# A change to a kernel

A Trainium2 kernel in raw Bass. Each change is traced through the code before it is run; then its result is given, and at the end why.

## The inputs

From the reference program:

~~~python
kernel_name = 'mk_gps_d1_gnn_r32_6d92fe'
~~~

The reference program's inputs, by name, type and shape:

~~~text
x: float32 [625, 1024]
src: int32 [10000]
dst: int32 [10000]
L0_gnn_W: float32 [4, 1024, 256]
L0_gnn_a_l: float32 [4, 256]
L0_gnn_a_r: float32 [4, 256]
L0_mix_w_qkv: float32 [1024, 3072]
L0_mix_w_o: float32 [1024, 1024]
L0_ffn_weight: float32 [1024, 1024]
L0_ffn_bias: float32 [1024]
~~~

## The kernel

This version passes the check below. Parts that the changes do not touch are left out, as marked.

~~~python
import concourse.bass as bass
from concourse import mybir
from contextlib import ExitStack
def gps_layer(nc, x, edges, a_lr, weights, ffn_weights, bias, out):
    f32, f32r, bf16 = mybir.dt.float32, mybir.dt.float32r, mybir.dt.bfloat16
    f16, i16, i32, fp8 = mybir.dt.float16, mybir.dt.int16, mybir.dt.int32, mybir.dt.float8e4
    ALU, ACT = mybir.AluOpType, mybir.ActivationFunctionType
    AX = mybir.AxisListType
    ds = bass.ds
    N, D = x.shape
    P = 125
    NT = N // P
    KT = D // 128
    HEADS, F = 4, 256
    CH = 512
    DK, PAIR = 64, 128
    NPAIR = D // PAIR
    HP = NPAIR // 2
# ... lines 19 to 22 left out
    SPART = (N + 2) // 3
# ... lines 24 to 27 left out
    TILES = UNITS * UT
# ... lines 29 to 41 left out
    SLOPE, LN_EPS, DEN_EPS = 0.2, 1e-5, 1e-6
    Z_CH, KV_CH = 2, 4
    N1 = N // 2 // 2 * 2
    HALVES = [(slice(0, N1), slice(0, N1)), (slice(N1 - N % 2, N), slice(N1, N))]
# ... lines 46 to 49 left out
    NU = D // CH * KT
    ctx = ExitStack()
    with ctx:
# ... lines 53 to 55 left out
        KVO, CNT, MSK, ELB, GAT = 150592, 154752, 161024, 167296, 172320
        PHI, TERN, TMP, FRAW, IOTA, END = 174752, 184992, 193184, 203424, 207520, 209472
        ctx.enter_context(nc.sbuf_tensor("arena", [128, END], mybir.dt.uint8))
        def at(name, shape, dtype, offset):
            return nc.alloc_sbuf_tensor_at(name, shape, dtype, offset=base + offset)
        def sb(name, shape, dtype=f32):
            return ctx.enter_context(nc.sbuf_tensor(name, shape, dtype))
# ... lines 63 to 65 left out
        z_parts = at("z_parts", [P, 4, NT, CH], f32r, AREA)
        z_hi, z_lo = [z_parts[:, 0], z_parts[:, 3]], [z_parts[:, 1], z_parts[:, 2]]
        k_sb = at("k_sb", [P, NT, CH], f32, AREA + 40960)
        v_sb = at("v_sb", [P, NT, HP, 2, DK + 1], f32, AREA + 51200)
# ... lines 70 to 85 left out
        route_c = at("route_c", [P, RSLOTS, BG, TILES, TWO], f16, AREA + 32256)
        HOME = AREA + 61696
        count_iota = at("count_iota", [128, SPART, TWO], f16, HOME)
        unit_col = at("unit_col", [P, UPAD], i32, HOME + 1696)
        slot_v = at("slot_v", [128, TILES], f16, HOME + 1920)
        slot_f = at("slot_f", [128, 2, TILES], f32, HOME + 2144)
        slot_d = at("slot_d", [128, TILES], f16, HOME + 3008)
        slot_s = at("slot_s", [128, TILES], f16, HOME + 3232)
        alr_first = at("alr_first", [P, 2, 2, F], f32, TERN)
        alr_late, alr_last = at("alr_late", [P, 3, F], f32, HOME), at("alr_last", [P, F], f32, IOTA + 928)
        alr = [[alr_first[:, i // 2, i % 2, :] for i in range(4)], [alr_late[:, i, :] for i in range(3)] + [alr_last[:]]]
        OH_AT = [o + 5376 * i for o in (AREA + 30720, CNT) for i in range(5)]
        onehot_d = [at(f"onehot_d{i}", [128, BG, P, TWO], f16, o) for i, o in enumerate(OH_AT)]
        onehot_s = [at(f"onehot_s{i}", [128, BG, SPART, TWO], f16, o + 2016) for i, o in enumerate(OH_AT)]
        wo_hi = at("wo_hi", [128, KT, D], f32r, AREA)
        wo_lo = at("wo_lo", [128, KT, D], f32r, AREA + 32768)
        w_raw = at("w_raw", [128, QUAD, CH], f32, RAW)
# ... lines 103 to 109 stand in the diff
        q_t = at("q_t", [128, NPAIR, N], f32, CNT)
        score = at("score", [P, 2, N], f32, GAT)
        exp_a = at("exp_a", [P, N], f32, GAT + 5024)
        exp_b = at("exp_b", [P, N], f32, GAT + 7552)
        prob = at("prob", [P, 2, N], f32, GAT + 10080)
        pt_hi = at("pt_hi", [P, NT, P], f32r, GAT + 15104)
        pt_lo = at("pt_lo", [P, NT, P], f32r, GAT + 17632)
        diag = at("diag", [P, 2, NT, P], f32, FRAW)
        junk = [at("junk", [P, ELS, F], f32, AREA + 30720 + 5 * 5376), at("junk_late", [P, ELS, F], f32, FRAW)]
        normed = at("normed", [P, NT, D], f32, RAW)
        norm_t = at("norm_t", [128, KT, N], f32, 20480)
        level = at("level", [128, 2, KT, P], f32, TMP)
        f_raw = at("f_raw", [128, 2, CH], f32, FRAW)
        above = at("above", [128, 2, CH], fp8, IOTA)
        bias_sb = at("bias_sb", [P, D], f32, PHI)
        quant_t = at("quant_t", [128, 2, KT, 128], bf16, PHI + 4096)
        tmp = at("tmp", [P, NT, CH], f32, TMP)
        rows = at("rows", [P, 2, D], f32, TMP)
        ident = sb("ident", [128, 128])
        ones = sb("ones", [128, 128])
        zeros = sb("zeros", [P, CH], f16)
# ... lines 131 to 134 left out
        sm = sb("sm", [P, UPS, 6])
        ssum = sb("ssum", [P, UPS])
        rsum = sb("rsum", [P, UPS])
        den = sb("den", [P, 2, 2 * NPAIR])
        amax = sb("amax", [P, NT])
        extremes = sb("extremes", [P, NT, 6])
        abs_sum = sb("abs_sum", [128, NU + 1])
        scales = sb("scales", [128, 8])
        ps = ctx.enter_context(nc.psum_tensor("ps", [128, 8, 512], f32))
        pt_ps = ps[:, 5:8, :].rearrange("p b (c q) -> p (b c) q", q=128)
        AGG = 7
        def sem(name):
            return ctx.enter_context(nc.semaphore(name))
        edges_in, alr_in, alr_late_in, bias_in = sem("edges_in"), sem("alr_in"), sem("alr_late_in"), sem("bias_in")
        act_hi_in = sem("act_hi_in")
        x_in = [sem(f"x_in{t}") for t in range(NT)]
        raw_in = [sem(f"raw_in{s}") for s in range(QUAD)]
# ... lines 152 to 158 stand in the diff
        oh_ready, oh_used = sem("oh_ready"), sem("oh_used")
        count_done = sem("count_done")
        bank_free = sem("bank_free")
        ln_s, ln_r, ln_std = sem("ln_s"), sem("ln_r"), sem("ln_std")
        row_mid, row_ready, row_t = sem("row_mid"), sem("row_ready"), sem("row_t")
        act_ready = sem("act_ready")
        up = sem("up")
        w_hi_ready, w_ready = sem("w_hi_ready"), sem("w_ready")
        w_lo_z = sem("w_lo_z")
        buckets_in = sem("buckets_in")
        w_used = sem("w_used")
        proj_done = sem("proj_done")
        z_hi_ready, z_used = sem("z_hi_ready"), sem("z_used")
        el = sem("el")
        diag_ready = sem("diag_ready")
        el_ps, el_free = sem("el_ps"), sem("el_free")
        st = sem("st")
# ... lines 176 to 181 left out
        q_done, q_min, q_exp, q_ready = sem("q_done"), sem("q_min"), sem("q_exp"), sem("q_ready")
        ones_v, kv_done, kv_free = sem("ones_v"), sem("kv_done"), sem("kv_free")
        f_abs, fscale, fs_ps = sem("f_abs"), sem("fscale"), sem("fs_ps")
        f_above, f_tern = sem("f_above"), sem("f_tern")
        num_done, at_den, at_rec, attn_ready = sem("num_done"), sem("at_den"), sem("at_rec"), sem("attn_ready")
        attn_t, attn_hi, attn_lo = sem("attn_t"), sem("attn_hi"), sem("attn_lo")
# ... lines 188 to 191 left out
        held, quant, quant_ready = sem("held"), sem("quant"), sem("quant_ready")
        biased, ffn_done, y_ready, stored = sem("biased"), sem("ffn_done"), sem("y_ready"), sem("stored")
        LNB = 11
        KEPT = 3
        PARTS = [(0, CH), (CH, D)]
        LAST_PARTS = [(0, CH), (CH, CH + CH // 2), (CH + CH // 2, D)]
        NUNIT = HEADS * NT
        UNIT_STEPS = [5, 6, 7, 9, 10, 11, 12, 13, 14, 15]
        PHI_UNIT = UNIT_STEPS.index(KT + 1)
        EL_STEP = 1
        def unit(u):
            return u // NT, u % NT
        def row_ps(t, b):
            return ps[:, (5, 3, 1)[t % 3] + b, :].rearrange("p (c q) -> p c q", q=128)[:, :, :P]
        def stream_q(i):
            return RQ + i if i < QUAD else RQ + QUAD + 2 * (i - QUAD) + 1
        def stream_o(i):
# ... lines 209 to 215 stand in the diff
            return 2 * (t % 2) + i
        def norm_bank(t, b):
            return ps[:, 4 + 2 * (t % 2) + b, :].rearrange("p (c q) -> p c q", q=128)[:, :, :P]
        def norm_part(t, b):
            return norm_t[:, 4 * b:4 * b + 4, t * P:(t + 1) * P] if t < KEPT else norm_bank(t, b)
        block = ctx.enter_context(nc.Block())
        @block.sync
        def _(sp):
            CUTS = [(0, P // 16 * 16), (P // 16 * 16, P)]
            for lo, hi in CUTS:
                sp.dma_start(edge_i[lo:hi, :, :], edges.rearrange("a (p t) -> p a t", p=P)[lo:hi, :, :])\
                  .then_inc(edges_in, 16)
            for t in range(NT):
                if t == NT - 1:
                    for s in range(QUAD):
                        sp.dma_start(w_raw[:, s, :], weights[s]).then_inc(raw_in[s], 16)
                for lo, hi in CUTS:
                    sp.dma_start(x_sb[lo:hi, t, :], x[t * P + lo:t * P + hi, :]).then_inc(x_in[t], 16)
            def load_quad(q, z=False):
                for s in range(QUAD):
# ... lines 236 to 239 left out
                    sp.dma_start(w_raw[:, s, :], weights[ds(q * QUAD + s, 1)].rearrange("a p n -> p (a n)"))\
# ... lines 241 to 243 left out
            for lo, hi in CUTS:
                sp.dma_start(alr_first[lo:hi].rearrange("p s a f -> p s (a f)"),
                             bass.AP(a_lr.tensor, 0, [[0, hi - lo], [D, 2], [1, CH]])).then_inc(alr_in, 16)
# ... lines 247 to 256 left out
            with sp.Fori(QA, NSTREAM // QUAD) as q:
                load_quad(q)
                for s in range(2):
                    u = q * 2 + (s + 2 - 2 * QA)
                    sp.wait_ge(f_tern, u - 1)
                    sp.dma_start(f_raw[:, s, :], ffn_weights[ds(u, 1)].rearrange("a p n -> p (a n)"))\
# ... lines 263 to 269 left out
            for t in range(NT):
                for i, (lo, hi) in enumerate(parts_of(t)):
                    sp.wait_ge(y_ready, 2 * t + i + 1)
                    for r0, r1 in CUTS:
                        sp.dma_start(out[t * P + r0:t * P + r1, lo:hi], x_sb[r0:r1, t, lo:hi]).then_inc(stored, 16)
            sp.wait_ge(stored, 2 * 16 * (2 * NT + 1))
        @block.gpsimd
        def _(pool):
            pool.memset(zeros[:], 0.0).then_inc(zeros_in, 1)
            pool.iota(count_iota[:], [[1, SPART], [0, TWO]], base=0, channel_multiplier=0,
                      allow_small_or_imprecise_dtypes=True).then_inc(consts, 1)
            pool.memset(ones[:], 1.0).then_inc(consts, 1)
            pool.memset(ones_h[:], 1.0).then_inc(consts, 1)
            pool.memset(ident[:], 0.0).then_inc(consts, 1)
            pool.wait_ge(consts, 4)
            pool.affine_select(out=ident[:], in_=ident[:], compare_op=ALU.not_equal, fill=1.0, base=0,
                               pattern=[[-1, 128]], channel_multiplier=1).then_inc(consts, 1)
            pool.affine_select(out=below[:], in_=ones_h[:], compare_op=ALU.is_gt, fill=0.0, base=0,
                               pattern=[[1, P]], channel_multiplier=-1).then_inc(consts, 1)
            def lo_unit(s, n):
                pool.wait_ge(w_hi_ready, n + 1)
                pool.tensor_tensor(w_lo[:, s, :], w_raw[:, s, :], w_hi[:, s, :].bitcast(f32),
# ... lines 292 to 298 stand in the diff
                for g in range(2 * KT):
                    if g in UNIT_STEPS:
                        pool.wait_ge(agg_free, j * UPS + (UNIT_STEPS.index(g) + 2))
                    lo_unit(g % QUAD, j * 2 * KT + (ZU + QUAD + g))
            def lo_q(i):
                pool.wait_ge(w_hi_ready, stream_q(i) + 1)
                pool.tensor_tensor(w_lo[:, i % QUAD, :], w_raw[:, stream_q(i) % QUAD, :],
                                   w_hi[:, i % QUAD, :].bitcast(f32), ALU.subtract).then_inc(w_ready, 1)
            def lo_o(i):
                c, k = i // KT, i % KT
                pool.wait_ge(w_hi_ready, stream_o(i) + 1)
                pool.tensor_tensor(wo_lo[:, k, c * CH:(c + 1) * CH], w_raw[:, stream_o(i) % QUAD, :],
                                   wo_hi[:, k, c * CH:(c + 1) * CH].bitcast(f32),
                                   ALU.subtract).then_inc(w_ready, 1)
            for i in range(NU):
                lo_o(i)
                if i + QUAD < NU:
                    lo_q(i + QUAD)
            pool.wait_ge(bias_in, 2 * 16)
            for t in range(NT):
# ... lines 319 to 321 left out
                for lo in range(0, D, D // 4):
                    sl = slice(lo, lo + D // 4)
                    pool.tensor_tensor(x_sb[:, t, sl], x_sb[:, t, sl], bias_sb[:, sl], ALU.add).then_inc(biased, 1)
        @block.scalar
        def _(act):
            def hi_unit(slot):
                act.activation(w_hi[:, slot, :], w_raw[:, slot, :], ACT.Copy).then_inc(w_hi_ready, 1)
            def row(t):
# ... lines 330 to 332 left out
                act.activation(rows[:, t % 2, :], x_sb[:, t, :], ACT.Identity, bias=ln[:, t, 8:9], scale=ln[:, t, 6:7])\
# ... lines 334 to 381 left out
            for k in range(KT - 1):
# ... lines 383 to 386 left out
                elif k in (QUAD, QUAD + 1):
                    abs_of(2 * k)
                    abs_of(2 * k + 1)
            for nt in range(NT):
                act.wait_ge(proj_done, nt + 1)
                act.wait_ge(z_used, nt + 1)
                act.activation(tmp[:, nt, :], ps[:P, nt, :], ACT.Copy).then_inc(bank_free, 1)
# ... lines 394 to 404 left out
            for nt in range(NT):
                act.wait_ge(proj_done, NT + (nt + 1))
                act.activation(z_late[:, nt, :], ps[:P, nt, :], ACT.Copy).then_inc(bank_free, 1)
            step_split(1, KT - 1, 4)
            act.wait_ge(count_done, 8)
            for nt in range(NT):
                act.activation(counts[:, nt, :2 * SPART], ps[:P, nt, :2 * SPART], ACT.Copy).then_inc(count_out, 1)
            for b in range(3):
                n = min(2, NT - 2 * b)
                act.activation(counts[:, 2 * b:2 * b + n, 2 * SPART:],
                               ps[:P, NT + b, :n * SPART].rearrange("p (n s) -> p n s", s=SPART)[:, :, :N - 2 * SPART],
                               ACT.Copy).then_inc(count_out, 1)
            act.dma_start(alr_late[:, :2, :], bass.AP(a_lr.tensor, CH, [[0, P], [F, 2], [1, F]])).then_inc(alr_late_in, 16)
            act.dma_start(alr_late[:, 2, :], bass.AP(a_lr.tensor, D + CH, [[0, P], [1, F]])).then_inc(alr_late_in, 16)
            split_z(1, z_late)
            def copy_k(j):
                for nt in range(NT):
                    act.wait_ge(proj_done, (j * 2 + Z_CH) * NT + (nt + 1))
                    act.wait_ge(k_ready, j * NT + (nt + 1))
                    act.activation(tmp[:, nt, :], ps[:P, nt, :], ACT.Copy).then_inc(bank_free, 1)
# ... lines 425 to 434 left out
            with act.Fori(0, 2) as j:
                for g in range(2 * KT):
# ... lines 437 to 451 left out
                    elif g == 2 * KT - 1:
                        for nt in range(NT):
# ... lines 454 to 456 left out
                            act.activation(v_sb[:, nt, :, :, 0:DK],
                                           ps[:P, nt, :].rearrange("p (r h f) -> p r h f", h=2, f=DK),
# ... lines 459 to 463 left out
            def hi_at(dst, pos):
                act.wait_ge(raw_in[pos % QUAD], 16 * (pos // QUAD + 1))
                act.activation(dst, w_raw[:, pos % QUAD, :], ACT.Copy).then_inc(w_hi_ready, 1)
# ... lines 467 to 473 left out
            def exp_q(r):
                for h, (_, kept) in enumerate(HALVES):
                    act.wait_ge(q_min, 2 * r + h + 1)
                    act.activation(q_t[:, r, kept], q_t[:, r, kept], ACT.Exp).then_inc(q_exp, 1)
            def attn_hi_part(t, b):
                act.wait_ge(attn_t, 2 * t + b + 1)
                act.activation(act_hi[:, 4 * b:4 * b + 4, t * P:(t + 1) * P],
                               ps[:, 4 + b, :].rearrange("p (c q) -> p c q", q=128)[:, :, :P],
# ... lines 482 to 484 left out
            for i in range(NU):
                hi_at(wo_hi[:, i % KT, i // KT * CH:(i // KT + 1) * CH], stream_o(i))
# ... lines 487 to 494 left out
            def second_rows(t):
                act.wait_ge(ln_b, LNB * t + LNB)
                for h in range(2):
                    half = slice(h * CH, (h + 1) * CH)
# ... lines 499 to 526 left out
        def _(dve):
            def rstd_step(i, c, signal, n, stride=1):
                if i > 0:
                    dve.wait_ge(signal, n + stride * (i - 1) + 1)
                if i == 0:
                    dve.reciprocal(c[:, 2:3], c[:, 1:2]).then_inc(signal, 1)
                elif i == 1:
                    dve.tensor_scalar(c[:, 3:4], c[:, 2:3], c[:, 0:1], c[:, 2:3],
                                      ALU.mult, ALU.mult).then_inc(signal, 1)
                elif i == 2:
# ... lines 537 to 540 left out
            def buckets():
# ... lines 542 to 561 left out
                dve.tensor_tensor(member.rearrange("p (b e) -> p b e", e=ET), bucket_iota[:],
                                  edge_c.rearrange("p (o e) -> p o e", o=1).broadcast_to([P, NB, ET]),
# ... lines 564 to 579 left out
            def places():
                before, total = ps[:P, 7, :NB], ps[:P, 7, NB:2 * NB]
# ... lines 582 to 596 left out
                dve.tensor_tensor(place[:], upto[:, 1:].rearrange("p (b e) -> p b e", e=ET),
                                  bucket[:, 6, :].rearrange("p (b o) -> p b o", o=1).broadcast_to([P, NB, ET]),
# ... lines 599 to 610 left out
            def unit_columns():
                u = [unit_t[:, i, :] for i in range(4)]
                dve.tensor_tensor(unit_b[:], bucket[:, 2, :].rearrange("p (o b) -> p o b", o=1).broadcast_to([P, UPAD, NB]),
                                  count_iota[:P, :UPAD, 0:1].broadcast_to([P, UPAD, NB]), ALU.is_le).then_inc(ranked, 1)
# ... lines 615 to 625 left out
            def route_onehots(i):
# ... lines 627 to 629 left out
                def of(t, n):
                    return t[:, BATCH * i:BATCH * (i + 1)].rearrange("p (g o t) -> p g o t", o=1, t=TWO).broadcast_to([P, BG, n, TWO])
                def counted(n):
                    return count_iota[:P, :n, :].rearrange("p (o n) t -> p o n t", o=1).broadcast_to([P, BG, n, TWO])
# ... lines 634 to 637 left out
            def decode():
                dve.wait_ge(route_used, NROUTE)
                dve.tensor_copy(slot_v[:], ps[:, 7, :TILES]).then_inc(slots, 1)
# ... lines 641 to 649 left out
            def count_onehots(i):
# ... lines 651 to 653 left out
                def of(t, n):
                    return t[:, BATCH * i:BATCH * i + TWO * g].rearrange("p (g o t) -> p g o t", o=1, t=TWO).broadcast_to([128, g, n, TWO])
                def counted(n):
                    return count_iota[:, :n, :].rearrange("p (o n) t -> p o n t", o=1).broadcast_to([128, g, n, TWO])
                dve.tensor_tensor(onehot_d[slot][:, :g], counted(P), of(slot_d, P), ALU.is_equal).then_inc(oh_ready, 1)
                dve.tensor_tensor(onehot_s[slot][:, :g], counted(SPART), of(slot_s, SPART), ALU.is_equal).then_inc(oh_ready, 1)
            def statistics(t):
                dve.wait_ge(x_in[t], 2 * 16)
                for h in range(2):
                    dve.bn_stats(bn[:, h, :], x_sb[:, t, h * CH:(h + 1) * CH]).then_inc(ln_s, 1)
# ... lines 664 to 674 left out
            def split_lo(t):
                for b in range(2):
                    sl = (slice(None), slice(4 * b, 4 * b + 4), slice(t * P, (t + 1) * P))
# ... lines 678 to 726 left out
            def z_dots(c, nt, heads=(0, 1)):
                src = (tmp, z_late)[c]
                for a in heads:
                    for side in range(2):
# ... lines 731 to 734 left out
                        dve.scalar_tensor_tensor(
                            out=junk[c][:, 2 * a + side, :], in0=src[:, nt, a * F:(a + 1) * F], scalar=1.0,
# ... lines 737 to 743 left out
            def diagonals(j):
                for a in range(2):
# ... lines 746 to 748 left out
                    dve.tensor_tensor(diag[:, a, :, :],
                                      ident[:P, :P].rearrange("p (a q) -> p a q", a=1).broadcast_to([P, NT, P]),
                                      elr[:, :, col:col + 1].broadcast_to([P, NT, P]), ALU.mult).then_inc(diag_ready, 1)
            def scale_of():
                dve.wait_ge(fs_ps, 1)
                dve.tensor_scalar(scales[:, 0:1], ps[:, 7, 0:1], 1.0 / (D * D), None, ALU.mult).then_inc(fscale, 1)
# ... lines 755 to 791 left out
            dve.memset(v_sb[:, :, :, :, DK:DK + 1], 1.0).then_inc(ones_v, 1)
# ... lines 793 to 800 left out
            def scores(u, j):
# ... lines 802 to 805 left out
                dve.tensor_scalar(er, elr[:, dt, ds(j * 2 + (HEADS + a), 1)], 0.0, None, ALU.add).then_inc(st, 1)
# ... lines 807 to 833 left out
            def add_gat(u, j):
# ... lines 835 to 838 left out
                dve.reciprocal(rsum[:, u:u + 1], rsum[:, u:u + 1]).then_inc(rs, 1)
                dve.wait_ge(rs, un * 2 + 2)
                dve.wait_ge(agg_done, un + 2)
                cols = ds(j * 2 * F + a * F, F)
                dve.scalar_tensor_tensor(x_sb[:, dt, cols], ps[:P, AGG, :F], rsum[:, u:u + 1],
                                         x_sb[:, dt, cols], ALU.mult, ALU.add).then_inc(agg_free, 1)
            for j in range(2):
# ... lines 846 to 856 left out
                for u in range(UPS):
                    if u == PHI_UNIT:
                        for nt in range(NT):
                            phi_min(j, nt)
                    take(u, j)
                    if u + 2 < UPS:
                        scores(u + 2, j)
                    if u + 1 < UPS:
                        probs(u + 1, j)
                    if PHI_UNIT <= u < PHI_UNIT + NT:
                        phi_end(j, u - PHI_UNIT)
                    elif j == 0:
                        nt, a = late.pop(0)
                        z_dots(1, nt, [a])
                    add_gat(u, j)
                if j == 0:
                    for nt, a in late:
                        z_dots(1, nt, [a])
                    dve.wait_ge(el, Z_CH * NT * ELS + 1)
# ... lines 876 to 888 stand in the diff
                if u >= 2:
                    dve.wait_ge(f_tern, u - 1)
                dve.tensor_scalar(above[:, b, :], f_raw[:, b, :], scales[:, 1:2], None, ALU.is_gt,
                                  saturate=False).then_inc(f_above, 1)
                dve.wait_ge(f_above, u + 1)
# ... lines 894 to 920 stand in the diff
                dve.tensor_tensor(act_lo[sl], ps[:, 4 + b, :].rearrange("p (c q) -> p c q", q=128)[:, :, :P],
                                  act_hi[sl].bitcast(f32), ALU.subtract).then_inc(attn_lo, 1)
            def q_ps(r, h):
                cols, kept = HALVES[h]
                return ps[:, 2 * (r % 2) + h, kept.start - cols.start:kept.stop - cols.start]
            for r in range(NPAIR):
# ... lines 927 to 935 stand in the diff
                                      ALU.min).then_inc(q_min, 1)
                for h, (_, kept) in enumerate(HALVES):
                    dve.wait_ge(q_exp, 2 * r + h + 1)
                    dve.scalar_tensor_tensor(q_t[:, r, kept], q_ps(r, h), 1.0,
                                             q_t[:, r, kept], ALU.add, ALU.max).then_inc(q_ready, 1)
                if r < NPAIR - 1:
                    ternary(2 * r)
                    ternary(2 * r + 1)
            def minimum(t, i):
                lo, hi = parts_of(t)[i]
                dve.tensor_reduce(extremes[:, t, 2 * i + 1:2 * i + 2], x_sb[:, t, lo:hi], axis=AX.X,
                                  op=ALU.min).then_inc(x1, 1)
            def second_ln(t):
                parts = parts_of(t)
                n, c = LNB * t, ln[:, t, :]
                piece = min(hi - lo for lo, hi in parts)
                for i, (lo, hi) in enumerate(parts):
                    p = 2 * t + i
                    dve.wait_ge(wo_done, p + 1)
                    dve.tensor_tensor_reduce(out=x_sb[:, t, lo:hi], in0=ps[:P, part_bank(t, i), :hi - lo],
# ... lines 956 to 959 left out
                    for at_ in range(lo, hi, piece):
                        last = dve.bn_stats(bn[:, at_ // piece, :], x_sb[:, t, at_:at_ + piece])
                        last.then_inc(x1 if at_ + piece == hi else ln_p, 1)
                    if i + 1 < len(parts):
                        minimum(t, i)
                np_ = len(parts)
# ... lines 966 to 974 left out
                dve.wait_ge(ln_std, NT + t + 1)
                rstd_step(0, c, ln_b, n + 3, 2)
                dve.wait_ge(x1, 3 * (2 * t + np_))
                dve.tensor_scalar(extremes[:, t, :2 * np_], extremes[:, t, :2 * np_], c[:, 7:8], None,
                                  ALU.add).then_inc(ln_b, 1)
                rstd_step(1, c, ln_b, n + 3, 2)
                dve.wait_ge(ln_b, n + 5)
                dve.tensor_reduce(c[:, 8:9], extremes[:, t, :2 * np_], axis=AX.X, op=ALU.max,
                                  apply_absolute_value=True).then_inc(ln_b, 1)
                rstd_step(2, c, ln_b, n + 3, 2)
                dve.wait_ge(ln_b, n + 8)
                rstd_step(3, c, ln_b, n + 3, 2)
                dve.wait_ge(ln_b, n + 9)
                if t == 0:
                    dve.tensor_tensor(amax[:, 0:1], c[:, 8:9], c[:, 6:7], ALU.mult).then_inc(ln_b, 1)
                else:
# ... lines 991 to 1001 stand in the diff
                        ternary(2 * NPAIR - 2 + t)
                second_ln(t)
            dve.wait_ge(gm_ps, 1)
            dve.reduce_max(scales[:, 6:7], ps[:, 3, :P], axis=AX.X).then_inc(gm, 1)
            dve.wait_ge(gm, 1)
            dve.reciprocal(scales[:, 4:5], scales[:, 6:7]).then_inc(gm, 1)
            dve.wait_ge(gm, 2)
            dve.tensor_scalar(scales[:, 7:8], scales[:, 4:5], 127.0, None, ALU.mult).then_inc(gm, 1)
            dve.wait_ge(gm, 3)
            def quantise(t):
                for step, b in [(0, 0), (1, 0), (0, 1), (1, 1)] if t == 0 else [(0, 0), (0, 1), (1, 0), (1, 1)]:
                    part = level[:, t % 2, 4 * b:4 * b + 4, :]
                    if step == 0:
                        if t < KEPT:
                            dve.wait_ge(norm_out, 2 * t + b + 1)
                        else:
                            dve.wait_ge(norm_ps, 2 * t + b + 1)
                        dve.tensor_scalar(part, norm_part(t, b), scales[:, 7:8], 127.0,
                                          ALU.mult, ALU.min).then_inc(held, 1)
                    else:
                        dve.wait_ge(held, 2 * t + b + 1)
                        dve.tensor_scalar(part, part, -128.0, MAGIC, ALU.max, ALU.add).then_inc(quant, 1)
            def finish(t):
                dve.wait_ge(biased, 4 * (t + 1))
                for i, (lo, hi) in enumerate(parts_of(t)):
                    dve.wait_ge(ffn_done, 2 * t + i + 1)
                    dve.scalar_tensor_tensor(x_sb[:, t, lo:hi], ps[:P, part_bank(t, i), :hi - lo],
# ... lines 1029 to 1043 left out
        def _(pe):
            def three_pass(dst, a, b, first, last):
                pe.matmul(dst, a[0], b[0], start=first, stop=False)
                pe.matmul(dst, a[0], b[1], start=False, stop=False)
                return pe.matmul(dst, a[1], b[0], start=False, stop=last)
            def keep_clock(n, bank=5):
                for _ in range(n):
                    pe.matmul(ps[:P, bank, :], zeros[:, :P], zeros[:], start=True, stop=True)
            def row_transposes(t):
                pe.wait_ge(row_ready, t + 1)
                for b in range(2):
                    if t >= 3:
                        pe.wait_ge(act_ready, 2 * (t - 3) + b + 1)
                    for c in range(4):
                        last = pe.transpose(row_ps(t, b)[:, c, :],
                                            rows[:, t % 2, (4 * b + c) * 128:(4 * b + c + 1) * 128], ident[:P, :P])
                    last.then_inc(row_t, 1)
            def route(i):
                slot = i % RSLOTS
                pe.wait_ge(routes, 3 * i + 3)
                for j in range(BATCH):
                    g, t = j // TWO, j % TWO
                    last = pe.matmul(ps[:, 7, :TILES], route_p[:, slot, g, :, t], route_c[:, slot, g, :, t],
                                     start=i == 0 and j == 0, stop=i == NROUTE - 1 and j == BATCH - 1)
                last.then_inc(route_used, 1)
# ... lines 1069 to 1076 left out
            def first_steps(nt):
# ... lines 1078 to 1080 left out
                rws = slice(nt * P, (nt + 1) * P)
                for k in range(QUAD):
                    last = three_pass(ps[:P, nt, :], (act_hi[:, k, rws], act_lo[:, k, rws]),
                                      (w_hi[:, k, :], w_lo[:, k, :]), k == 0, False)
                    if nt == NT - 1:
                        last.then_inc(w_used, 1)
# ... lines 1087 to 1092 left out
            pe.matmul(ps[:P, 7, :NB], below[:], row_tot[:], start=True, stop=True)
            pe.matmul(ps[:P, 7, NB:2 * NB], ones_h[:], row_tot[:], start=True, stop=True).then_inc(totals, 1)
            for nt in range(2, NT):
                first_steps(nt)
            def step(ci, k, unit_no, slot):
# ... lines 1098 to 1101 left out
                for nt in range(NT):
# ... lines 1103 to 1106 left out
                    rws = slice(nt * P, (nt + 1) * P)
                    last = three_pass(ps[:P, nt, :], (act_hi[:, k, rws], act_lo[:, k, rws]),
                                      (w_hi[:, slot, :], w_lo[:, slot, :]), k == 0, k == KT - 1)
                    if k == KT - 1:
                        last.then_inc(proj_done, 1)
                if k < KT - 1:
                    last.then_inc(w_used, 1)
# ... lines 1114 to 1118 left out
            for k in range(KT):
# ... lines 1120 to 1123 left out
                elif k == 1:
                    pe.wait_ge(cols_ready, 1)
                elif k == KT - 2:
                    pe.wait_ge(fscale, 1)
                    pe.wait_ge(slots, 1)
                    pe.matmul(ps[:, 7, 0:1], ones[:], abs_sum[:, NU:NU + 1], start=True, stop=True).then_inc(fs_ps, 1)
                if k > 0:
                    unit_at += load_units(k - 1)
            flat = ps[:P].rearrange("p b n -> p (b n)")
            for b in (5, 6, 7, 0, 1, 2, 3, 4):
                if b == 7:
                    pe.wait_ge(fscale, 2)
                elif b < NT:
                    pe.wait_ge(bank_free, NT + b + 1)
                pe.matmul(ps[:P, b, :2 * SPART], zeros[:, :P], zeros[:, :2 * SPART], start=True, stop=False)
            for u in range(UNITS):
                if u % ULOAD == 0 and u // ULOAD >= KT - 1:
                    unit_at += load_units(u // ULOAD)
                for i in range(u * UT, (u + 1) * UT):
# ... lines 1143 to 1145 left out
                    last = pe.matmul(flat[:, ds(unit_at[u], SPART)], onehot_d[slot][:, g, :, t], onehot_s[slot][:, g, :, t],
                                     start=False, stop=False)
                    if i % BATCH == BATCH - 1:
                        last.then_inc(oh_used, 1)
                unit_at[u] = None
            for b in range(8):
                pe.matmul(ps[:P, b, :2], zeros[:, :P], zeros[:, :2], start=False, stop=True).then_inc(count_done, 1)
            pe.sem_inc(kv_done, 1)
            pe.sem_inc(agg_done, 1)
            pe.sem_inc(agg_free, 1)
            pe.sem_inc(kv_free, 1)
            with pe.Fori(0, 2) as j:
                for g in range(2 * KT):
                    u = UNIT_STEPS.index(g) if g in UNIT_STEPS else None
                    if u is not None:
                        a, dt = unit(u)
                        un = j * UPS + u
                        pe.wait_ge(pr, un * 2 + 3)
                        for s in range(NT):
                            last = pe.transpose(pt_ps[:P, s, :P], prob[:, u % 2, s * P:(s + 1) * P], ident[:P, :P])
                        last.then_inc(pt_done, 1)
                    ci = j * 2 + (Z_CH + g // KT)
                    step(ci, g % KT, ci * KT + (g % KT + 1), g % QUAD)
                    if g == EL_STEP:
                        pe.wait_ge(count_out, 8)
# ... lines 1171 to 1177 stand in the diff
                            for s in range(NT):
                                last = pe.matmul(pt_ps[:P, a * NT + s, :P], ones[:P, :P], diag[:, a, s, :],
                                                 start=True, stop=True)
                            last.then_inc(el_ps, 1)
                    if u is not None:
                        pe.wait_ge(pt_ready, un + 1)
                        pe.wait_ge(agg_free, un + 1)
                        for s in range(NT):
                            high, low = [z_parts[:, i, s, a * F:(a + 1) * F].rearrange("p o f -> p (o f)")
                                         for i in (ds(j * 3, 1), ds(j + 1, 1))]
                            last = three_pass(ps[:P, AGG, :F], (pt_hi[:, s, :], pt_lo[:, s, :]),
                                              (high, low), s == 0, s == NT - 1)
                        last.then_inc(agg_done, 1)
                pe.wait_ge(bank_free, (j * 2 + (Z_CH + 1)) * NT + NT)
                pe.wait_ge(k_ready, j * NT + 2 * NT)
                for b in range(2):
                    for r in range(2):
                        pr_ = 2 * b + r
                        for nt in range(NT):
                            for h in range(2):
                                col = pr_ * PAIR + h * DK
                                last = pe.matmul(ps[h * DK:(h + 1) * DK, 5 + b, r * (DK + 1):(r + 1) * (DK + 1)],
# ... lines 1200 to 1221 stand in the diff
                    last = pe.transpose(ps[:, 4 + b, c * 128:c * 128 + P],
                                        rows[:, t % 2, (4 * b + c) * 128:(4 * b + c + 1) * 128], ident[:P, :P])
                last.then_inc(attn_t, 1)
            for i in range(NU):
                r, slot = i // 2, i % QUAD
                pe.wait_ge(w_ready, stream_q(i) + 1)
                for c in range(4):
                    k = 4 * (i % 2) + c
                    blk = slice(c * 128, (c + 1) * 128)
                    for h, (cols, _) in enumerate(HALVES):
                        if k == 0 and r >= 2:
                            pe.wait_ge(q_ready, 2 * (r - 2) + h + 1)
                        last = three_pass(ps[:, 2 * (r % 2) + h, :cols.stop - cols.start],
                                          (w_hi[:, slot, blk], w_lo[:, slot, blk]),
                                          (act_hi[:, k, cols], act_lo[:, k, cols]), k == 0, k == KT - 1)
                        if k == KT - 1:
                            last.then_inc(q_done, 1)
# ... lines 1239 to 1245 stand in the diff
                    numerator(0, 1)
                elif i == 14:
                    attn_transposes(0, 0)
            def product(t, i, k0, k1):
                lo, hi = parts_of(t)[i]
                for k in range(k0, k1):
                    if t == 0:
                        pe.wait_ge(w_ready, stream_o(lo // CH * KT + k) + 1)
                    if k % 4 == 0:
                        pe.wait_ge(attn_lo, 2 * t + k // 4 + 1)
                    if k == 0:
                        if t < 2:
                            pe.wait_ge(q_ready, 2 * NPAIR - 2 + 2 * t)
                        else:
                            pe.wait_ge(x1, 3 * (2 * (t - 2) + i % 2) + 1 if i < 2 else 3 * 2 * (t - 1) + 1)
                    rws = slice(t * P, (t + 1) * P)
                    last = three_pass(ps[:P, part_bank(t, i), :hi - lo], (act_hi[:, k, rws], act_lo[:, k, rws]),
                                      (wo_hi[:, k, lo:hi], wo_lo[:, k, lo:hi]), k == 0, k == KT - 1)
                if k1 == KT:
                    last.then_inc(wo_done, 1)
            H, T2 = KT // 2, KT - 2
            product(0, 0, 0, 2)
            numerator(0, 2)
            product(0, 0, 2, H)
# ... lines 1270 to 1278 stand in the diff
            attn_transposes(1, 1)
# ... lines 1280 to 1287 stand in the diff
                    for b in range(2):
                        attn_transposes(t + 1, b)
                product(t, 1, H, KT)
            product(NT - 1, 2, 0, KT)
            def norm_transposes(t):
                for b in range(2):
                    pe.wait_ge(normed_in, 2 * t + b + 1)
                    if t >= 2:
                        pe.wait_ge(norm_out, 2 * (t - 2) + b + 1)
                    for c in range(4):
                        last = pe.transpose(norm_bank(t, b)[:, c, :],
                                            normed[:, t, (4 * b + c) * 128:(4 * b + c + 1) * 128], ident[:P, :P])
                    last.then_inc(norm_ps, 1)
            norm_transposes(0)
            norm_transposes(1)
            pe.wait_ge(x1, 3 * 2 * (NT - 1) + 1)
            keep_clock(6, 0)
            pe.wait_ge(ln_b, LNB * NT - 1)
            pe.matmul(ps[:, 3, :P], amax[:, NT - 1:NT].broadcast_to([P, 128]), ident[:P, :P],
# ... lines 1307 to 1310 left out
            def ffn(t, i, k0, k1):
# ... lines 1312 to 1314 left out
                for k in range(k0, k1):
                    if k % H == 0:
                        pe.wait_ge(quant_ready, 2 * t + k // H + 1)
                    last = pe.matmul(ps[:P, part_bank(t, i), :hi - lo], quant_t[:, t % 2, k, :P],
                                     tern[:, k, lo:hi], start=k == 0, stop=k == KT - 1)
                if k1 == KT:
                    last.then_inc(ffn_done, 1)
# ... lines 1322 to 1334 left out
def _units(w):
    rows, cols = w.shape
    return w.reshape(rows // 128, 128, cols // 512, 512).transpose(2, 0, 1, 3).reshape(-1, 128, 512)
def _lay_out(src, dst, W, a_l, a_r, w_qkv, w_o, weight):
# ... lines 1339 to 1347 left out
    for i in range(len(o)):
        mixed.append(o[i:i + 1])
        if i + first < len(q):
            mixed.append(q[i + first:i + first + 1])
    weights = np.concatenate([z, k[:h], v[:h], k[h:], v[h:], *mixed])
    return {
        "edges": np.stack([src, dst]),
# ... lines 1355 to 1358 left out
def kernel(x, src, dst, L0_gnn_W, L0_gnn_a_l, L0_gnn_a_r, L0_mix_w_qkv, L0_mix_w_o, L0_ffn_weight, L0_ffn_bias):
# ... lines 1360 to 1363 left out
    arrays.update(_lay_out(*(np.asarray(a) for a in (src, dst, L0_gnn_W, L0_gnn_a_l, L0_gnn_a_r,
# ... lines 1365 to 1374 left out
~~~

## The check

Each version is built for the chip and then run in the instruction-level simulator with its race detector on. The run must end, and the outputs must be finite and agree with the reference within bounds. A version can fail by a data race, a semaphore race, a deadlock, NaN or inf, wrong values, a read of memory that it has not written, or a refusal by the build. The simulator fills memory that was never written with NaN and refuses most reads of bytes that still belong to an earlier tile. The race detector takes semaphore waits and drains, with what follows from them, as order. Queue order serves between TensorE's matmuls and transposes, except in the row-tile case below; on another engine it does not order a compute instruction's write after an earlier compute instruction's read, whatever the distance. It also counts as data races, when nothing orders them, two engines on one PSUM bank and 32-partition quadrant, reads included; two matmuls from different row tiles of one tiling mode into one bank and quadrant; and two Pool instructions in which different Q7 cores both read or both write the same 16 partitions, the cores being counted from each operand's start partition. A wait on an engine's compute instruction covers its earlier compute instructions. Most reads of SBUF or PSUM bytes last written under another tensor's name are refused, padding included.

## Change 1, to the kernel above

~~~diff
--- before.py
+++ after.py
@@ -103,7 +103,7 @@
         w_hi = at("w_hi", [128, QUAD, CH], f32r, WHI)
         w_lo = at("w_lo", [128, QUAD, CH], f32r, WLO)
         tern = at("tern", [128, KT, D], fp8, TERN)
-        kv_blocks = at("kv_blocks", [128, NPAIR, PAIR + 2], f32, KVO)
+        kv_heads = at("kv_heads", [128, NPAIR, DK + 1], f32, KVO)
         counts = at("counts", [P, NT, N], i16, CNT)
         no_edge = at("no_edge", [P, NT, N], bf16, MSK)
         el_rows = at("el_rows", [P, 2, N], f32, ELB)
@@ -152,7 +152,6 @@
         f_in = [sem(f"f_in{s}") for s in range(2)]
         consts = sem("consts")
         zeros_in = sem("zeros_in")
-        kv_zero = sem("kv_zero")
         edge, masks, totals, ranked = sem("edge"), sem("masks"), sem("totals"), sem("ranked")
         routes, route_used = sem("routes"), sem("route_used")
         slots, cols_ready, count_out = sem("slots"), sem("cols_ready"), sem("count_out")
@@ -209,7 +208,14 @@
             return RQ + QUAD + 2 * i if i < NU - QUAD else RQ + NU + i
         NSTREAM = RQ + 2 * NU
         EARLY = RQ + QUAD
-        PB = [3, 3, 2]
+        CHUNKS = [(0, 3), (3, 6), (6, NPAIR)]
+        IN_BANK = CH // (DK + 1)
+        def chunk_of(t, b):
+            return CHUNKS[b] if t == 0 else (0, NPAIR)
+        def chunks(t):
+            return 0 if t == 0 else len(CHUNKS) - 1 + t
+        def attn_ops(t):
+            return 0 if t == 0 else 2 * len(CHUNKS) + 1 + 3 * (t - 1)
         def parts_of(t):
             return LAST_PARTS if t == NT - 1 else PARTS
         def part_bank(t, i):
@@ -292,7 +298,6 @@
                                    ALU.subtract).then_inc(w_ready, 1)
             for s in range(QUAD):
                 lo_unit(s, s)
-            pool.memset(kv_blocks[:], 0.0).then_inc(kv_zero, 1)
             pool.wait_ge(w_lo_z, ZU)
             pool.sem_inc(w_ready, ZU)
             with pool.Fori(0, 2) as j:
@@ -876,13 +881,8 @@
                     diagonals(1)
                 for b in range(2):
                     dve.wait_ge(kv_done, j * 2 + (b + 2))
-                    dve.wait_ge(kv_zero, 1)
-                    for h in range(2):
-                        rws = slice(h * DK, (h + 1) * DK)
-                        src = ps[rws, 5 + b, :2 * (DK + 1)].rearrange("p (r f) -> p r f", f=DK + 1)
-                        dst = kv_blocks[rws, ds(j * HP + 2 * b, 2), :]
-                        dve.tensor_copy(dst[:, :, h * DK:(h + 1) * DK], src[:, :, :DK]).then_inc(kv_free, 1)
-                        dve.tensor_copy(dst[:, :, PAIR + h:PAIR + h + 1], src[:, :, DK:DK + 1]).then_inc(kv_free, 1)
+                    dve.tensor_copy(kv_heads[:, ds(j * HP + 2 * b, 2), :],
+                                    ps[:, 5 + b, :2 * (DK + 1)].rearrange("p (r f) -> p r f", f=DK + 1)).then_inc(kv_free, 1)
             def ternary(u):
                 b, c, k = u % 2, u // KT, u % KT
                 dve.wait_ge(f_in[b], 16 * ((NU + u) // 2 + 1))
@@ -894,27 +894,28 @@
                 dve.scalar_tensor_tensor(tern[:, k, c * CH:(c + 1) * CH], f_raw[:, b, :], scales[:, 2:3],
                                          above[:, b, :], ALU.is_lt, ALU.subtract,
                                          saturate=False).then_inc(f_tern, 1)
-            def attention(t, parts):
-                for b in parts:
-                    dve.wait_ge(num_done, 3 * t + b + 1)
-                    src, dv = num_of(b), den_of(t, b)
-                    dve.tensor_scalar(dv, src[:, :, PAIR:PAIR + 2], DEN_EPS, None, ALU.add).then_inc(at_den, 1)
-                for b in parts:
-                    dve.wait_ge(at_den, 3 * t + b + 1)
-                    dve.reciprocal(den_of(t, b), den_of(t, b)).then_inc(at_rec, 1)
-                for b in parts:
-                    dve.wait_ge(at_rec, 3 * t + b + 1)
-                    if t >= 2 and b == 0:
-                        dve.wait_ge(attn_t, 2 * (t - 1))
-                    src, dv, n = num_of(b), den_of(t, b), PB[b]
-                    dst = rows[:, t % 2, 3 * b * PAIR:(3 * b + n) * PAIR].rearrange("p (r f) -> p r f", f=PAIR)
-                    for h in range(2):
-                        dve.tensor_tensor(dst[:, :, h * DK:(h + 1) * DK], src[:, :, h * DK:(h + 1) * DK],
-                                          dv[:, :, h:h + 1].broadcast_to([P, n, DK]), ALU.mult).then_inc(attn_ready, 1)
-            def num_of(b):
-                return ps[:P, 7 - b, :PB[b] * (PAIR + 2)].rearrange("p (r f) -> p r f", f=PAIR + 2)
-            def den_of(t, b):
-                return den[:, t % 2, 6 * b:6 * b + 2 * PB[b]].rearrange("p (r h) -> p r h", h=2)
+            def attention(t, b=0):
+                r0, r1 = chunk_of(t, b)
+                held = den[:, t % 2, :].rearrange("p (r h) -> p r h", h=2)
+                dst = rows[:, t % 2, :].rearrange("p (r h f) -> p r h f", h=2, f=DK)
+                pieces = []
+                for h in range(2):
+                    n = min(r1, IN_BANK) - r0
+                    src = ps[:P, 7 - h, r0 * (DK + 1):(r0 + n) * (DK + 1)].rearrange("p (r f) -> p r f", f=DK + 1)
+                    pieces.append((src, held[:, r0:r0 + n, h:h + 1], dst[:, r0:r0 + n, h, :], n))
+                if r1 > IN_BANK:
+                    src = ps[:P, 5, :2 * (DK + 1)].rearrange("p (h f) -> p h f", f=DK + 1)
+                    pieces.append((src, held[:, IN_BANK, :].rearrange("p (h o) -> p h o", o=1), dst[:, IN_BANK, :, :], 2))
+                dve.wait_ge(num_done, chunks(t) + b + 1)
+                for src, dv, _, _ in pieces:
+                    dve.tensor_scalar(dv, src[:, :, DK:DK + 1], DEN_EPS, None, ALU.add).then_inc(at_den, 1)
+                dve.wait_ge(at_den, attn_ops(t) + 2 * b + len(pieces))
+                dve.reciprocal(held[:, r0:r1, :], held[:, r0:r1, :]).then_inc(at_rec, 1)
+                dve.wait_ge(at_rec, chunks(t) + b + 1)
+                if t >= 2:
+                    dve.wait_ge(attn_t, 2 * (t - 1))
+                for src, dv, to, n in pieces:
+                    dve.tensor_tensor(to, src[:, :, :DK], dv.broadcast_to([P, n, DK]), ALU.mult).then_inc(attn_ready, 1)
             def attn_split(t, b):
                 dve.wait_ge(attn_hi, 2 * t + b + 1)
                 sl = (slice(None), slice(4 * b, 4 * b + 4), slice(t * P, (t + 1) * P))
@@ -927,9 +928,9 @@
                 if r == NPAIR - 1:
                     attn_split(0, 0)
                 if r == 4:
-                    attention(0, [0])
+                    attention(0, 0)
                 elif r == 6:
-                    attention(0, [1])
+                    attention(0, 1)
                 for h, (_, kept) in enumerate(HALVES):
                     dve.wait_ge(q_done, 2 * r + h + 1)
                     dve.tensor_scalar(q_t[:, r, kept], q_ps(r, h), 0.0, None,
@@ -991,11 +992,11 @@
                     dve.scalar_tensor_tensor(amax[:, t:t + 1], c[:, 8:9], c[:, 6:7], amax[:, t - 1:t],
                                              ALU.mult, ALU.max).then_inc(ln_b, 1)
                 dve.tensor_scalar(c[:, 9:10], c[:, 7:8], c[:, 6:7], None, ALU.mult).then_inc(ln_b, 1)
-            attention(0, [2])
+            attention(0, 2)
             attn_split(0, 1)
             for t in range(NT):
                 if t + 1 < NT:
-                    attention(t + 1, range(3))
+                    attention(t + 1)
                     attn_split(t + 1, 0)
                     attn_split(t + 1, 1)
                     if t < 2:
@@ -1171,7 +1172,7 @@
                         for a in range(2):
                             pe.wait_ge(diag_ready, j * 2 + (a + 1))
                             if a == 0:
-                                pe.wait_ge(kv_free, j * 8 + 1)
+                                pe.wait_ge(kv_free, j * 2 + 1)
                             else:
                                 pe.wait_ge(agg_free, j * UPS + 1)
                                 pe.wait_ge(fscale, 2)
@@ -1200,22 +1201,30 @@
                                                  k_sb[:, nt, col:col + DK], v_sb[:, nt, pr_, h, :],
                                                  start=nt == 0, stop=nt == NT - 1)
                     last.then_inc(kv_done, 1)
-            def numerator(t, b):
-                if t > 0 and b < 2:
-                    pe.wait_ge(attn_ready, 6 * t)
-                elif t > 0:
+            def numerator(t, b=0):
+                def head(r, h):
+                    dst = ps[:P, 7 - h, r * (DK + 1):(r + 1) * (DK + 1)] if r < IN_BANK else \
+                        ps[:P, 5, h * (DK + 1):(h + 1) * (DK + 1)]
+                    return pe.matmul(dst, q_t[h * DK:(h + 1) * DK, r, t * P:(t + 1) * P],
+                                     kv_heads[h * DK:(h + 1) * DK, r, :], start=True, stop=True)
+                r0, r1 = chunk_of(t, b)
+                if t > 0:
+                    pe.wait_ge(attn_ready, attn_ops(t))
                     pe.wait_ge(attn_lo, 2 * t)
-                for r in range(3 * b, 3 * b + PB[b]):
-                    if t == 0:
-                        pe.wait_ge(q_ready, 2 * r + 1)
-                    elif t == 1 and r == 0:
-                        pe.wait_ge(q_ready, 2 * NPAIR)
-                    i = r - 3 * b
-                    last = pe.matmul(ps[:P, 7 - b, i * (PAIR + 2):(i + 1) * (PAIR + 2)],
-                                     q_t[:, r, t * P:(t + 1) * P], kv_blocks[:, r, :], start=True, stop=True)
+                if t == 0:
+                    pe.wait_ge(q_ready, 2 * (r1 - 1) + 1)
+                elif t == 1:
+                    pe.wait_ge(q_ready, 2 * NPAIR)
+                shift = 1 if r1 > IN_BANK else 0
+                if shift:
+                    head(r1 - 1, 1)
+                for r in range(r0, r1):
+                    last = head(r, 0)
+                    if r < r1 - shift:
+                        last = head(r, 1)
                 last.then_inc(num_done, 1)
             def attn_transposes(t, b):
-                pe.wait_ge(attn_ready, 6 * t + 4 + 2 * b)
+                pe.wait_ge(attn_ready, attn_ops(t) + (4 if t == 0 else 2) if b == 0 else attn_ops(t + 1))
                 if t > 0:
                     pe.wait_ge(attn_lo, 2 * t - 1 + b)
                 for c in range(4):
@@ -1239,7 +1248,7 @@
                 if i % 2 == 0:
                     last.then_inc(w_used, 1)
                 if i == 8:
-                    pe.wait_ge(kv_free, 2 * 8 + 1)
+                    pe.wait_ge(kv_free, 2 * 2 + 1)
                     pe.wait_ge(agg_free, NUNIT + 1)
                     numerator(0, 0)
                 elif i == 12:
@@ -1270,9 +1279,7 @@
             product(0, 1, 0, 2)
             attn_transposes(0, 1)
             product(0, 1, 2, H)
-            numerator(1, 0)
-            numerator(1, 1)
-            numerator(1, 2)
+            numerator(1)
             product(0, 0, H, KT)
             product(0, 1, H, T2)
             attn_transposes(1, 0)
@@ -1280,8 +1287,7 @@
             product(0, 1, T2, KT)
             for t in range(1, NT):
                 if t + 1 < NT:
-                    for b in range(3):
-                        numerator(t + 1, b)
+                    numerator(t + 1)
                 product(t, 0, 0, KT)
                 product(t, 1, 0, H)
                 if t + 1 < NT:
~~~

### Trace

1. The hunks in order.
 - `kv_blocks` [128, 8, 130] becomes `kv_heads` [128, NPAIR, DK + 1] f32 at KVO.
 - Semaphore `kv_zero` goes.
 - `PB` becomes `CHUNKS`, `IN_BANK`, `chunk_of`, `chunks`, `attn_ops`.
 - The Pool memset of the KVO area goes.
 - The DVE evacuation of banks 5 and 6 becomes one `tensor_copy` per b, with `kv_free` +1.
 - `attention` is rewritten over banks 7, 6, 5, `den`, `rows`, `at_den`, `at_rec`, `attn_ready`. Its callers change.
 - `kv_free` waits become `j * 2 + 1` and `2 * 2 + 1`.
 - `numerator` becomes per-head matmuls with 64 contraction rows. `attn_transposes` gets a new wait, and numerators for t > 0 become one call.

2. `kv_heads` takes 8*65*4 = 2080 bytes against 4160 before, inside KVO..CNT. The copies write `ds(j * HP + 2 * b, 2)`: pairs 0-1, 2-3, 4-5, 6-7, on all 128 partitions. The kv matmuls fill `ps[h * DK:(h + 1) * DK, 5 + b, ...]` for h = 0 and 1, so all 128 partitions are written before being read. Each head's 64 values plus its ones column land on its own partitions. No zero block is read any more, so losing the memset leaves no unwritten read.

3. `kv_free` starts at 1 by `pe.sem_inc(kv_free, 1)` and gains 2 per j. The waits are 1 at j=0, 3 at j=1 and 5 before `numerator(0, 0)`. All four copies are covered by the last one.

4. Do `num_done` counts agree? For t=0 three chunks give 1, 2, 3, and attention waits b+1. `chunks(1)` = 3, so t=1 waits 4; t=4 waits `chunks(4)`+1 = 7. PE issues 3+4 = 7 increments. They agree.

5. `IN_BANK` = 512 // 65 = 7. At t=0, chunks (0,3) and (3,6) give two pieces each; (6,8) gives n=1 twice plus the bank 5 piece, three. The total is 7 = `attn_ops(1)`. For t > 0 there are three pieces each, so `attn_ops(2)` = 10 and `attn_ops(4)` = 16. `at_den` at t=0, b=2 waits 0+4+3 = 7, which is right; at t=1 it waits 7+3 = 10. `at_rec` gets one per chunk and is awaited as `chunks(t) + b + 1`.

6. Shapes: the bank 5 view is [P, 2, 65]; `held[:, IN_BANK, :]` becomes [P, 2, 1], broadcast to [P, 2, 64]; the target `dst[:, 7, :, :]` is [P, 2, 64]. For t > 0 banks 7 and 6 hold 7*65 = 455 columns, inside 512. Each DVE instruction has at most one PSUM tensor input. The local name `held` shadows the semaphore only inside `attention`, where the semaphore is not used.

7. Chunks 0 and 1 of t=0 now both use banks 7 and 6, where formerly each had its own. Can PE write chunk 1 while DVE reads chunk 0? `numerator(0, 1)` waits `q_ready` 2*5+1 = 11. That increment belongs to r=5, and DVE ran `attention(0, 0)` at r=4, earlier in its queue. Chunk 2 waits 15, from r=7, after `attention(0, 1)` at r=6. A wait covers earlier instructions of that engine, so both reuses are ordered.

8. Does that introduce a cycle? At r=4 DVE needs `num_done` 1, issued after i=8 and needing `q_ready` 5 from r=2, besides `kv_free` 5 and `agg_free` NUNIT + 1, both from earlier DVE work. At r=6 it needs `num_done` 2, issued after i=12 with `q_ready` 11 from r=5. Chunk 2 follows `product(0, 0, 0, 2)` and needs 15, which DVE reaches after `attn_split(0, 0)`; its transposes are issued at i=14. `numerator(1)` needs `attn_ready` 7 and `attn_lo` 2, both produced from work already issued. No cycle.

9. Transposes: (0,0) waits 4, giving pairs 0..5 while it reads 0..3. For t > 0, b=0 waits `attn_ops(t)` + 2, giving pairs 0..6. b=1 waits `attn_ops(t + 1)`, all pairs. Transpose b=1 writes bank 5 only after the bank 5 piece was read, and `numerator(t)` waits `attn_lo` 2t before writing bank 5 again. `rows` reuse waits `attn_t` 2*(t-1). `den[:, t % 2]` reuse is covered through `num_done`, whose numerator waited `attn_ready`.

10. The matmuls themselves: the operands `q_t[h * DK:(h + 1) * DK, ...]` and `kv_heads[h * DK:(h + 1) * DK, r, :]` start at partition 0 or 64 together. By the Trainium skill's TensorE page, the row tile follows where the operands start, so h=0 and h=1 are two row tiles of the 64-row mode. For r < 7 the target is bank 7 for h=0 and bank 6 for h=1, so different row tiles never share those banks.

11. For r=7 both go to bank 5: `ps[:P, 5, h * (DK + 1):(h + 1) * (DK + 1)]`, columns 0:65 and 65:130, on the same 125 partitions, hence the same quadrants. Disjoint columns do not help: the PSUM page counts collisions per bank and quadrant and leaves synchronization between row tiles to software.

12. Does anything order the two? In chunk 2 of t=0 the order is head(7,1), head(6,0), head(6,1), head(7,0). For t > 0 it is head(7,1), then 14 others, then head(7,0). All waits precede head(7,1); none lies between, and no drain does. `shift` supplies distance only. head(6,1) shares a row tile with head(7,1) but writes bank 6; the pair to be ordered is head(7,1) and head(7,0), two row tiles in bank 5, where queue order does not serve. The TensorE page reports matmuls starting and ending in program order, which makes a physical overlap at this distance unlikely, but the check's stated order comes from waits and drains here.

13. Weighing: counts, coverage, reuse of banks 7 and 6 and liveness all close. The remaining fault is the bank 5 pair, present on every schedule and first met in `numerator(0, 2)`. The doubt is whether the detector credits the intervening same-row-tile matmul as order. The forecast is a data race on bank 5.

Verdict before the run: it fails with a data race (chance of passing: 40 in 100).

### Result

The version failed with a data race.

~~~text
PsumBankConflict: PSUM bank conflict (core 0): PE WRITE(ps) and the earlier PE WRITE(ps) both use PSUM bank 5, partitions 0-31, and nothing orders them: the earlier instruction is PE instruction #1880 and engine PE is only synchronized with PE instructions through #1873. PSUM collision: two Tensor Engine matmuls from different row tiles (stationary operands at SBUF partitions 64 and 0, tiling mode 64x128) write the same PSUM bank quadrant (partitions 0-124 and 0-124) without ordering. The PE array runs different row tiles of one tiling mode concurrently; on trn2 this is NRT error 1004 (PSUM_COLLISION) at 4 or more fp32 columns per matmul and silently wrong sums at 1-2 columns.
Prior Instruction I-4913 :  PE Matmult wait:S[q_ready]>=15 out=[dt.float32@ps_set+2625:[[4096, 125], [1, 65]]] in=[dt.float32@kv_heads_107_set+33735:[[520, 64], [1, 65]], dt.float32@q_t_111_set+324375:[[5000, 64], [1, 125]]] start_tensor_calc=True stop_tensor_calc=True tile_size=(64, 128) tile_position=(64, 0) 
Current Instruction I-4916 :  PE Matmult out=[dt.float32@ps_set+2560:[[4096, 125], [1, 65]]] in=[dt.float32@kv_heads_107_set+455:[[520, 64], [1, 65]], dt.float32@q_t_111_set+4375:[[5000, 64], [1, 125]]] start_tensor_calc=True stop_tensor_calc=True tile_size=(64, 128) tile_position=(0, 0)  update:S[num_done]++1
~~~

## Trying a fix

Steps 11 and 12 found it: I-4913 is head(7, 1), row tile 64, and I-4916 is head(7, 0), row tile 0, both in bank 5 quadrants. PE is synchronized only through #1873, before #1880. Here each of the two row tiles gets its own bank; bank 4 is reusable.

~~~diff
--- before.py
+++ after.py
@@ -905,5 +905,5 @@
                     pieces.append((src, held[:, r0:r0 + n, h:h + 1], dst[:, r0:r0 + n, h, :], n))
                 if r1 > IN_BANK:
-                    src = ps[:P, 5, :2 * (DK + 1)].rearrange("p (h f) -> p h f", f=DK + 1)
+                    src = ps[:P, 4:6, :DK + 1]
                     pieces.append((src, held[:, IN_BANK, :].rearrange("p (h o) -> p h o", o=1), dst[:, IN_BANK, :, :], 2))
                 dve.wait_ge(num_done, chunks(t) + b + 1)
@@ -1205,5 +1205,5 @@
                 def head(r, h):
                     dst = ps[:P, 7 - h, r * (DK + 1):(r + 1) * (DK + 1)] if r < IN_BANK else \
-                        ps[:P, 5, h * (DK + 1):(h + 1) * (DK + 1)]
+                        ps[:P, 4 + h, :DK + 1]
                     return pe.matmul(dst, q_t[h * DK:(h + 1) * DK, r, t * P:(t + 1) * P],
                                      kv_heads[h * DK:(h + 1) * DK, r, :], start=True, stop=True)
@@ -1216,14 +1216,10 @@
                 elif t == 1:
                     pe.wait_ge(q_ready, 2 * NPAIR)
-                shift = 1 if r1 > IN_BANK else 0
-                if shift:
-                    head(r1 - 1, 1)
                 for r in range(r0, r1):
-                    last = head(r, 0)
-                    if r < r1 - shift:
-                        last = head(r, 1)
+                    for h in range(2):
+                        last = head(r, h)
                 last.then_inc(num_done, 1)
             def attn_transposes(t, b):
-                pe.wait_ge(attn_ready, attn_ops(t) + (4 if t == 0 else 2) if b == 0 else attn_ops(t + 1))
+                pe.wait_ge(attn_ready, 4 if t == 0 and b == 0 else attn_ops(t + 1))
                 if t > 0:
                     pe.wait_ge(attn_lo, 2 * t - 1 + b)
~~~

Pair 7 now uses bank 4 for h=0 and bank 5 for h=1, so no bank receives both row tiles. Before `numerator(0, 2)`, `q_ready` 15 follows `attn_split(0, 0)`; later numerators wait for `attn_lo` 2t. Transposes for t > 0 await all three pieces before overwriting bank 4. Piece counts stay unchanged. A left-out use of bank 4, or a further hidden race, is the remaining risk; passing is likely. Chance of passing: 88 in 100.

The patched version passed the check.

The run confirms that separate banks for pair 7 satisfy the check; the patched version was not run on a chip. The patch cures the fault and keeps the per-head matmuls and the smaller `kv_heads`. It gives up an overlap: for t > 0 the b=0 transposes now wait for the third piece as well, which bank 4 requires. Dropping the `shift` order was not tested alone. A bank for each row tile is one way to mend it; a wait on PE that covers the first matmul, placed before the second, would also give the order the check asks for, and it was not tried.

## Why change 1 failed

The check and the message state the rule: queue order does not serve between two TensorE matmuls from different row tiles of one tiling mode into one bank and quadrant; the disjoint columns here still conflict. Before the change, one matmul per pair over `q_t[:, r, ...]` and `kv_blocks[:, r, :]` contracted all 128 rows, so no row-tile pair existed.

The PSUM page and the message confirm the hazard on trn2 (error 1004 at 4 or more columns; here 65). Whether these two overlap in time behind two intervening matmuls is not run; the TensorE page's in-order start and end leaves it unclear.

The trace in hindsight. Steps 10 to 12 decided it and hold: two row tiles, one bank 5, two matmuls between, and no wait after head(7,1). The instruction ids, three apart, fit that order. The result settles the doubt of step 13: the intervening head(6,1), on the same row tile as head(7,1), gave the checker no order toward head(7,0). The closed counts recompute, among them `attn_ops(1)` = 7, seven `num_done` increments and the `kv_free` total of 5. In the numerators, banks 7 and 6 receive one row tile each and stay so in the patched version. Step 9's wait for two pieces was enough while no piece lay in bank 4; the patched version puts one there and waits for all three.

To carry over. When a full-contraction TensorE matmul is split into matmuls on different row tiles, here operands starting at partitions 0 and 64, check that each PSUM bank and quadrant receives only one row tile, or that a wait covering the earlier matmul, or a drain, lies between the two; disjoint columns and intervening matmuls did not satisfy the check.
